# A change to a kernel

A Trainium2 kernel in Tile for eight cores. Each change is traced through the code before it is run; then its result is given, and at the end why.

## The inputs

From the reference program:

~~~python
kernel_name = 'mk_adaln_d1_jaxref_r4_f8030c'
_drawn_inputs = setup_float32
def setup_float32(seed: int=0):
    np.random.seed(seed)
    _w = jnp.asarray
    def _L0_attn_setup():
        import jax, jax.numpy as jnp
        import numpy as np
        BATCH, SEQ, D_MODEL, D_STATE = (4, 1024, 512, 256)
        key = jax.random.key(0)
        kx, kb, kc = jax.random.split(key, 3)
        x = jax.random.normal(kx, (BATCH, SEQ, D_MODEL), dtype=jnp.float32)
        B = jax.random.normal(kb, (D_STATE, D_MODEL), dtype=jnp.float32) * 0.01
        C = jax.random.normal(kc, (D_MODEL, D_STATE), dtype=jnp.float32) * 0.01
        D = jnp.zeros((D_MODEL,), dtype=jnp.float32)
        return {'x': x, 'B': B, 'C': C, 'D': D}
    _L0_attn_in = _L0_attn_setup()
    def _L0_ffn_setup():
        import jax, jax.numpy as jnp
        import numpy as np
        E = 8
        K = 2
        DIM = 512
        INTER = 352
        N_SHARED = 2
        STD = 0.02
        key = jax.random.key(0)
        ks = jax.random.split(key, 9)
        B, S = (2, 512)
        return {'x': jax.random.normal(ks[0], (B, S, DIM), dtype=jnp.float32), 'gate_w': jax.random.normal(ks[1], (E, DIM), dtype=jnp.float32) * STD, 'router_bias': jnp.zeros((E,), dtype=jnp.float32), 'W1': jax.random.normal(ks[2], (E, DIM, INTER), dtype=jnp.float32) * STD, 'W3': jax.random.normal(ks[3], (E, DIM, INTER), dtype=jnp.float32) * STD, 'W2': jax.random.normal(ks[4], (E, INTER, DIM), dtype=jnp.float32) * STD, 'sw1': jax.random.normal(ks[5], (N_SHARED * INTER, DIM), dtype=jnp.float32) * STD, 'sw3': jax.random.normal(ks[6], (N_SHARED * INTER, DIM), dtype=jnp.float32) * STD, 'sw2': jax.random.normal(ks[7], (DIM, N_SHARED * INTER), dtype=jnp.float32) * STD}
    _L0_ffn_in = _L0_ffn_setup()
    _L0_c = _w((lambda *s: np.random.randn(*s).astype(np.float32) * 0.05)(1, 512))
    _L0_wmod = _w((lambda *s: np.random.randn(*s).astype(np.float32) * 0.05)(512, 6 * 512) * 512 ** (-0.5))
    _d = {'L0_attn_x': _L0_attn_in['x'], 'L0_attn_B': _L0_attn_in['B'], 'L0_attn_C': _L0_attn_in['C'], 'L0_attn_D': _L0_attn_in['D'], 'L0_ffn_gate_w': _L0_ffn_in['gate_w'], 'L0_ffn_router_bias': _L0_ffn_in['router_bias'], 'L0_ffn_W1': _L0_ffn_in['W1'], 'L0_ffn_W3': _L0_ffn_in['W3'], 'L0_ffn_W2': _L0_ffn_in['W2'], 'L0_ffn_sw1': _L0_ffn_in['sw1'], 'L0_ffn_sw3': _L0_ffn_in['sw3'], 'L0_ffn_sw2': _L0_ffn_in['sw2'], 'L0_c': _L0_c, 'L0_wmod': _L0_wmod}
    _x0 = _d['L0_attn_x']
    _d['L0_attn_x'] = jax.random.normal(jax.random.fold_in(jax.random.key(0), 1), (1, 2048, 512), dtype=_x0.dtype)
    del _x0
    return _d
def setup_float32(seed=0):
    import zlib
    import numpy as np
    out = dict(_drawn_inputs(seed))
    spreads = {'L0_attn_D': (0.0, 0.325), 'L0_ffn_router_bias': (0.0, 0.8)}
    factors = {'L0_attn_B': 6.532,
     'L0_attn_C': 6.521,
     'L0_ffn_gate_w': 8.0,
     'L0_ffn_W1': 7.96,
     'L0_ffn_W3': 7.806,
     'L0_ffn_W2': 7.794,
     'L0_ffn_sw1': 3.999,
     'L0_ffn_sw3': 3.911,
     'L0_ffn_sw2': 3.904}
    for name, (base, spread) in spreads.items():
        noise = np.random.default_rng([zlib.crc32(name.encode()), seed]).standard_normal(out[name].shape)
        drawn = base * np.exp(spread * noise) if base else spread * noise
        out[name] = jnp.asarray(drawn.astype(out[name].dtype))
    for name, factor in factors.items():
        out[name] = (out[name] * factor).astype(out[name].dtype)
    return out
def setup_inputs():
    return {k: jnp.asarray(v).astype(jnp.bfloat16) for k, v in setup_float32(0).items()}
~~~

## The kernel

This version passes the check below. Lines that stand in the diff are not repeated here, as marked.

~~~python
from concourse import mybir
import concourse.bass as bass
BF = mybir.dt.bfloat16
F32 = mybir.dt.float32
I32 = mybir.dt.int32
ACT = mybir.ActivationFunctionType
ALU = mybir.AluOpType
PE = mybir.EngineType.PE
G8 = [list(range(8))]
T = 256
D = 512
E = 8
HID = 352
SH = 704
MO = (0, 128, 224)
def input_shard_spec():
    every = ("core_a", "core_b", "hbm")
    return {"L0_attn_x": (None, every, None), "L0_wmod": (None, every)}
def kernel(tc, ins, outs):
    nc = tc.nc
    v, s, g, pe = nc.vector, nc.scalar, nc.gpsimd, nc.tensor
# ... lines 22 to 87 stand in the diff
        s.activation(sg[:], c_sb[:], ACT.Sigmoid)
# ... lines 89 to 221 stand in the diff
        maskb = K.tile([128, 2, E], BF, name="maskb")
        gates = K.tile([128, 2, E], F32, name="gates")
        gateb = K.tile([128, 2, E], BF, name="gateb")
        den = K.tile([128, 2], F32, name="den")
        posm = K.tile([128, 2, E], F32, name="posm")
        posb = K.tile([128, 2, E], BF, name="posb")
# ... lines 228 to 391 stand in the diff
~~~

## The check

Each version is built for the chip and then run in the instruction-level simulator with its race detector on. The run must end, and the outputs must be finite and agree with the reference within bounds. A version can fail by a data race, a semaphore race, a deadlock, NaN or inf, wrong values, a read of memory that it has not written, or a refusal by the build. The simulator fills memory that was never written with NaN and refuses most reads of bytes that still belong to an earlier tile. Tile gives a tile its slot at its first write; tiles of one tag take their slots in the order in which the code first writes them, while other ready work may be reordered; a deadlock over slots is found when the kernel is built.

## Change 1, to the kernel above

~~~diff
--- before.py
+++ after.py
@@ -22,66 +22,54 @@
     out = outs[0]
     with (
         tc.sbuf_pool(name="keep", bufs=1) as K,
-        tc.sbuf_pool(name="work", bufs=3) as W,
+        tc.sbuf_pool(name="work", bufs=4) as W,
+        tc.psum_pool(name="ps", bufs=1) as PS,
     ):
-        p1_cm = tc.sbuf_pool(name="first", bufs=1)
-        P1 = p1_cm.__enter__()
-        ps_cm = tc.psum_pool(name="ps", bufs=8)
-        PS = ps_cm.__enter__()
-        def bank(shape, dt=F32):
-            return PS.tile(shape, dt, name="bank", tag="bank")
+        banks = [PS.tile([128, 512], F32, name=f"bank{i}") for i in range(8)]
+        def f2(i):
+            return banks[i][:].rearrange("p (i f) -> p i f", i=2)
+        def b4(i):
+            return banks[i][:].bitcast(BF).rearrange("p (c f) -> p c f", c=4)
         c_sb = K.tile([128, 4], BF, name="c_sb")
-        wm = P1.tile([128, 4, 384], BF, name="wm")
-        x_sb = P1.tile([128, 2, D], BF, name="x_sb")
-        b_sb = P1.tile([128, 2, D], BF, name="b_sb")
-        cc_sb = P1.tile([128, 4, 256], BF, name="cc_sb")
-        d_sb = K.tile([128, 4], BF, name="d_sb")
-        gw_sb = P1.tile([8, D], BF, name="gw_sb")
+        wm = K.tile([128, 4, 384], BF, name="wm")
+        x_sb = K.tile([128, 2, D], BF, name="x_sb")
+        b_sb = K.tile([128, 2, D], BF, name="b_sb")
+        cc_sb = K.tile([128, 4, 256], BF, name="cc_sb")
+        d_row = K.tile([4, 128], BF, name="d_row")
+        gw_sb = K.tile([8, D], BF, name="gw_sb")
         rb_bc = K.tile([128, E], BF, name="rb_bc")
-        sw1 = P1.tile([128, 6, D], BF, name="sw1")
-        sw3 = P1.tile([128, 6, D], BF, name="sw3")
-        sw2 = P1.tile([128, 4, SH], BF, name="sw2")
+        sw1 = K.tile([128, 6, D], BF, name="sw1")
+        sw3 = K.tile([128, 6, D], BF, name="sw3")
+        sw2 = K.tile([128, 4, SH], BF, name="sw2")
         w1 = [K.tile([128, 4, HID], BF, name=f"w1_{e}") for e in range(E)]
         w3 = [K.tile([128, 4, HID], BF, name=f"w3_{e}") for e in range(E)]
         w2 = [K.tile([128, 3, D], BF, name=f"w2_{e}") for e in range(E)]
-        nc.sync.dma_start(out=wm[:], in_=ins["L0_wmod"][:, :].rearrange("(p k) n -> p k n", k=4))
-        s.dma_start(out=c_sb[:], in_=ins["L0_c"][0].rearrange("(p k) -> p k", k=4))
-        nc.sync.dma_start(out=x_sb[:], in_=ins["L0_attn_x"][0].rearrange("(a p) d -> p a d", p=128))
-        s.dma_start(out=b_sb[:], in_=ins["L0_attn_B"][:, :].rearrange("(a p) d -> p a d", p=128))
-        nc.sync.dma_start(out=cc_sb[:], in_=ins["L0_attn_C"][:, :].rearrange("(a p) d -> p a d", p=128))
-        s.dma_start(out=gw_sb[:], in_=ins["L0_ffn_gate_w"][:, :])
-        nc.sync.dma_start(out=d_sb[:], in_=ins["L0_attn_D"][:].rearrange("(c p) -> p c", p=128))
-        s.dma_start(out=rb_bc[:], in_=ins["L0_ffn_router_bias"][:].rearrange("(o e) -> o e", o=1).partition_broadcast(128) if False else ins["L0_ffn_router_bias"][:].unsqueeze(0).to_broadcast([128, E]))
-        for t, n in ((sw1, "L0_ffn_sw1"), (sw3, "L0_ffn_sw3")):
-            nc.sync.dma_start(out=t[:, 0:5, :], in_=ins[n][0:640, :].rearrange("(a p) d -> p a d", p=128))
-            nc.sync.dma_start(out=t[0:64, 5, :], in_=ins[n][640:704, :])
-        nc.sync.dma_start(out=sw2[:], in_=ins["L0_ffn_sw2"][:, :].rearrange("(a p) h -> p a h", p=128))
-        for e in range(E):
-            nc.sync.dma_start(out=w1[e][:], in_=ins["L0_ffn_W1"][e].rearrange("(c p) h -> p c h", p=128))
-            nc.sync.dma_start(out=w3[e][:], in_=ins["L0_ffn_W3"][e].rearrange("(c p) h -> p c h", p=128))
-        for e in range(E):
-            g.memset(w2[e][0:32, 2, :], 0.0)
-            nc.sync.dma_start(out=w2[e][:, 0:2, :], in_=ins["L0_ffn_W2"][e, 0:256, :].rearrange("(c p) d -> p c d", p=128))
-            nc.sync.dma_start(out=w2[e][32:128, 2, :], in_=ins["L0_ffn_W2"][e, 256:352, :])
         ident = K.tile([128, 128], BF, name="ident")
-        identf = P1.tile([128, 128], F32, name="identf")
         ones = K.tile([128, 128], BF, name="ones")
-        onesf = P1.tile([128, 128], F32, name="onesf")
-        d_f = K.tile([128, 4], F32, name="d_f")
-        v.tensor_copy(d_f[:], d_sb[:])
         upper = K.tile([128, 128], BF, name="upper")
         iota_r = K.tile([128, 256], BF, name="iota_r")
         iota_c = K.tile([128, 2], F32, name="iota_c")
         mhalf = K.tile([128, 2], F32, name="mhalf")
+        warm = K.tile([128, 2], F32, name="warm")
+        s.dma_start(out=c_sb[:], in_=ins["L0_c"][0].rearrange("(p k) -> p k", k=4))
+        nc.sync.dma_start(out=wm[:], in_=ins["L0_wmod"][:, :].rearrange("(p k) n -> p k n", k=4))
+        v.memset(warm[:], 0.0)
+        s.activation(warm[:, 0:1], warm[:, 1:2], ACT.Sigmoid)
+        nc.sync.dma_start(out=x_sb[:], in_=ins["L0_attn_x"][0].rearrange("(a p) d -> p a d", p=128))
+        nc.sync.dma_start(out=b_sb[:], in_=ins["L0_attn_B"][:, :].rearrange("(a p) d -> p a d", p=128))
+        nc.sync.dma_start(out=cc_sb[:], in_=ins["L0_attn_C"][:, :].rearrange("(a p) d -> p a d", p=128))
+        s.dma_start(out=gw_sb[:], in_=ins["L0_ffn_gate_w"][:, :])
+        s.dma_start(out=d_row[:], in_=ins["L0_attn_D"][:].rearrange("(c p) -> c p", p=128))
+        s.dma_start(out=rb_bc[:], in_=ins["L0_ffn_router_bias"][:].unsqueeze(0).to_broadcast([128, E]))
+        v.memset(ident[:], 0.0)
+        g.affine_select(out=ident[:], in_=ident[:], compare_op=ALU.not_equal, fill=1.0, base=0, pattern=[[-1, 128]], channel_multiplier=1)
         v.memset(ones[:], 1.0)
-        v.memset(onesf[:], 1.0)
         v.memset(mhalf[:], -0.5)
-        g.memset(identf[:], 0.0)
-        g.affine_select(out=identf[:], in_=identf[:], compare_op=ALU.not_equal, fill=1.0, base=0, pattern=[[-1, 128]], channel_multiplier=1)
-        v.tensor_copy(ident[:], identf[:])
         g.affine_select(out=upper[:], in_=ones[:], compare_op=ALU.is_gt, fill=0.0, base=0, pattern=[[1, 128]], channel_multiplier=-1)
         g.iota(iota_r[:], pattern=[[1, 256]], base=1, channel_multiplier=0, allow_small_or_imprecise_dtypes=True)
         g.iota(iota_c[:], pattern=[[128, 2]], base=1, channel_multiplier=1, allow_small_or_imprecise_dtypes=True)
+        for e in range(E):
+            v.memset(w2[e][0:32, 2, :], 0.0)
         sg = K.tile([128, 4], F32, name="sg")
         scf = K.tile([128, 4], F32, name="scf")
         sc = K.tile([128, 4, 2], BF, name="sc")
@@ -89,133 +77,209 @@
         v.tensor_tensor(scf[:], sg[:], c_sb[:], ALU.mult)
         v.tensor_copy(sc[:, :, 0], scf[:])
         v.tensor_tensor(sc[:, :, 1], scf[:], sc[:, :, 0], ALU.subtract)
-        mp = bank([128, 3, 2])
+        mp = banks[0][:, 0:6].rearrange("p (q i) -> p q i", i=2)
         for q in range(3):
             for k in range(4):
                 pe.matmul(mp[:, q, :], wm[:, k, q * 128:(q + 1) * 128], sc[:, k, :], start=(k == 0), stop=(k == 3))
         mine = K.tile([128, 3], F32, name="mine")
         mods = K.tile([128, 8, 3], F32, name="mods")
-        v.tensor_reduce(mine[:], mp[:], mybir.AxisListType.X, ALU.add)
+        got = v.tensor_reduce(mine[:], mp[:], mybir.AxisListType.X, ALU.add)
         with tc.collective(replica_groups=G8, shared_outs=[mods[:]], sems=1) as cc:
             (recv,) = cc.sems
             inc = cc.remote_dma_broadcast_einops(mods[:], mine[:], remote_sem=recv, repeat="R p f -> S p R f")
             cc.wait_inc(recv, inc, acquire=[mods[:]])
+        def stats(src, j, st, mv, rstd, nmr):
+            v.bn_stats(st[:, j, :], src)
+            v.bn_aggr(mv[:, j, :], st[:, j, :])
+            v.tensor_scalar(rstd[:, j:j + 1], mv[:, j, 1:2], 1e-5, None, ALU.add)
+            g.tensor_tensor(rstd[:, j:j + 1], rstd[:, j:j + 1], mhalf[:, j:j + 1], ALU.pow)
+            v.scalar_tensor_tensor(nmr[:, j:j + 1], mv[:, j, 0:1], -1.0, rstd[:, j:j + 1], ALU.mult, ALU.mult)
+        def norm(src, j, mv, rstd, nmr, full, hi, lo):
+            v.tensor_scalar(hi[:, j, :], src, mv[:, j, 0:1], rstd[:, j:j + 1], ALU.subtract, ALU.mult)
+            s.activation(full[:, j, :], src, ACT.Identity, bias=nmr[:, j:j + 1], scale=rstd[:, j:j + 1])
+            return v.tensor_tensor(lo[:, j, :], full[:, j, :], hi[:, j, :], ALU.subtract)
+        st1 = K.tile([128, 2, 6], F32, name="st1")
+        mv1 = K.tile([128, 2, 2], F32, name="mv1")
+        rs1 = K.tile([128, 2], F32, name="rs1")
+        nm1 = K.tile([128, 2], F32, name="nm1")
+        xf = K.tile([128, 2, D], F32, name="xf")
+        xhi = K.tile([128, 2, D], BF, name="xhi")
+        xlo = K.tile([128, 2, D], BF, name="xlo")
+        for j in range(2):
+            stats(x_sb[:, j, :], j, st1, mv1, rs1, nm1)
+        for j in range(2):
+            hold = norm(x_sb[:, j, :], j, mv1, rs1, nm1, xf, xhi, xlo)
+        def after(dma, inst):
+            tc.add_manual_dep(dma.ins, inst.ins.name, mybir.DependencyInfo(mybir.DependencyClass.Sync, mybir.DependencyReason.DATA), reason="the broadcast first")
+        first = True
+        for t, n in ((sw1, "L0_ffn_sw1"), (sw3, "L0_ffn_sw3")):
+            q = nc.sync.dma_start(out=t[:, 0:5, :], in_=ins[n][0:640, :].rearrange("(a p) d -> p a d", p=128))
+            if first:
+                after(q, hold)
+                first = False
+            nc.sync.dma_start(out=t[0:64, 5, :], in_=ins[n][640:704, :])
+        nc.sync.dma_start(out=sw2[:], in_=ins["L0_ffn_sw2"][:, :].rearrange("(a p) h -> p a h", p=128))
+        for e in range(E):
+            nc.sync.dma_start(out=w1[e][:], in_=ins["L0_ffn_W1"][e].rearrange("(c p) h -> p c h", p=128))
+            nc.sync.dma_start(out=w3[e][:], in_=ins["L0_ffn_W3"][e].rearrange("(c p) h -> p c h", p=128))
+        for e in range(E):
+            nc.sync.dma_start(out=w2[e][:, 0:2, :], in_=ins["L0_ffn_W2"][e, 0:256, :].rearrange("(c p) d -> p c d", p=128))
+            nc.sync.dma_start(out=w2[e][32:128, 2, :], in_=ins["L0_ffn_W2"][e, 256:352, :])
+        def flip(i, src, js=(0, 1)):
+            pt = b4(i)
+            for j in js:
+                for c in range(4):
+                    pe.transpose(pt[:, c, j * 128:(j + 1) * 128], src[:, j, c * 128:(c + 1) * 128], ident[:])
+            return pt
+        bT = K.tile([128, 4, 256], BF, name="bT")
+        s.copy(bT[:], flip(1, b_sb))
+        cT = K.tile([128, 2, D], BF, name="cT")
+        pt = banks[2][:].bitcast(BF).rearrange("p (n d) -> p n d", n=2)
+        for n in range(2):
+            for c in range(4):
+                pe.transpose(pt[:, n, c * 128:(c + 1) * 128], cc_sb[:, c, n * 128:(n + 1) * 128], ident[:])
+        v.tensor_copy(cT[:], pt)
+        gwT = K.tile([128, 4, E], BF, name="gwT")
+        d_f = K.tile([128, 4], F32, name="d_f")
+        pt = banks[0][:, 16:64].bitcast(BF)
+        for c in range(4):
+            pe.transpose(pt[:, c * E:(c + 1) * E], gw_sb[:, c * 128:(c + 1) * 128], ident[0:8, 0:8])
+        v.tensor_copy(gwT[:], pt[:, 0:32].rearrange("p (c e) -> p c e", c=4))
+        pe.transpose(pt[:, 32:36], d_row[:], ident[0:4, 0:4])
+        v.tensor_copy(d_f[:], pt[:, 32:36])
+        dD = K.tile([128, 4, 128], BF, name="dD")
+        for c in range(4):
+            v.tensor_scalar(dD[:, c, :], ident[:], d_f[:, c:c + 1], None, ALU.mult)
+        xhiT = K.tile([128, 4, T], BF, name="xhiT")
+        xloT = K.tile([128, 4, T], BF, name="xloT")
+        xcT = K.tile([128, 4, T], BF, name="xcT")
+        s.copy(xhiT[:], flip(3, xhi))
+        v.tensor_copy(xloT[:], flip(4, xlo))
+        parts = (xhiT, xloT, xcT)
+        pr = f2(5)
+        def pre(i):
+            for n in range(2):
+                for c in range(4):
+                    pe.matmul(pr[:, n, :], bT[:, c, n * 128:(n + 1) * 128], parts[i][:, c, :], start=(i == 0 and c == 0), stop=(i == 2 and c == 3), skip_group_check=True)
+        def skip(i):
+            for j in range(2):
+                for c in range(4):
+                    pe.matmul(banks[6 + j][:, c * 128:(c + 1) * 128], parts[i][:, c, j * 128:(j + 1) * 128], dD[:, c, :], start=(i == 0 and c == 0), stop=False, skip_group_check=True)
+        for i in range(2):
+            pre(i)
+        for i in range(2):
+            skip(i)
         m6 = mods[:].rearrange("p r f -> p (r f)").rearrange("p (j c) -> p j c", c=4)
-        one_c = K.tile([128, 2, 4], F32, name="one_c")
+        for c in range(4):
+            if c % 2 == 0:
+                v.tensor_scalar(xcT[:, c, :], xhiT[:, c, :], m6[:, 1, c:c + 1], m6[:, 0, c:c + 1], ALU.mult, ALU.add)
+            else:
+                s.activation(xcT[:, c, :], xhiT[:, c, :], ACT.Identity, bias=m6[:, 0, c:c + 1], scale=m6[:, 1, c:c + 1])
+        pre(2)
+        skip(2)
         sgn = K.tile([128, 2, 4], F32, name="sgn")
         gab = K.tile([128, 2, 4], F32, name="gab")
-        v.tensor_scalar(one_c[:], m6[:, 1::3, :], 1.0, None, ALU.add)
+        gh = K.tile([128, 2, 2, 4], BF, name="gh")
         v.tensor_scalar(sgn[:], m6[:, 2::3, :], 0.0, 2.0, ALU.is_ge, ALU.mult)
         v.scalar_tensor_tensor(gab[:], m6[:, 2::3, :], -1.0, m6[:, 2::3, :], ALU.mult, ALU.max)
         v.tensor_scalar(gab[:], gab[:], 0.25, None, ALU.max)
         v.scalar_tensor_tensor(gab[:], sgn[:], -1.0, gab[:], ALU.add, ALU.mult)
-        def norm(src_j, j, stats, mv, rstd, full, hi, lo):
-            v.bn_stats(stats[:, j, :], src_j)
-            v.bn_aggr(mv[:, j, :], stats[:, j, :])
-            v.tensor_scalar(rstd[:, j:j + 1], mv[:, j, 1:2], 1e-5, None, ALU.add)
-            g.tensor_tensor(rstd[:, j:j + 1], rstd[:, j:j + 1], mhalf[:, j:j + 1], ALU.pow)
-            v.tensor_scalar(full[:, j, :], src_j, mv[:, j, 0:1], rstd[:, j:j + 1], ALU.subtract, ALU.mult)
-            s.copy(hi[:, j, :], full[:, j, :])
-            v.tensor_tensor(lo[:, j, :], full[:, j, :], hi[:, j, :], ALU.subtract)
-        def flip(dst, src, copy):
-            pt = bank([128, 4, T], BF)
-            for j in range(2):
-                for c in range(4):
-                    pe.transpose(pt[:, c, j * 128:(j + 1) * 128], src[:, j, c * 128:(c + 1) * 128], ident[:])
-            if dst is not None:
-                copy(dst[:], pt[:])
-            return pt
-        st1 = K.tile([128, 2, 6], F32, name="st1")
-        mv1 = K.tile([128, 2, 2], F32, name="mv1")
-        rs1 = K.tile([128, 2], F32, name="rs1")
-        xf = P1.tile([128, 2, D], F32, name="xf")
-        xhi = P1.tile([128, 2, D], BF, name="xhi")
-        xlo = P1.tile([128, 2, D], BF, name="xlo")
-        for j in range(2):
-            norm(x_sb[:, j, :], j, st1, mv1, rs1, xf, xhi, xlo)
-        bT = P1.tile([128, 4, 256], BF, name="bT")
-        flip(bT, b_sb, s.copy)
-        gwT = K.tile([128, 4, E], BF, name="gwT")
-        pt = bank([128, 4, E], BF)
-        for c in range(4):
-            pe.transpose(pt[:, c, :], gw_sb[:, c * 128:(c + 1) * 128], ident[0:8, 0:8])
-        v.tensor_copy(gwT[:], pt[:])
-        cT = P1.tile([128, 2, D], BF, name="cT")
-        pt = bank([128, 2, D], BF)
+        v.tensor_copy(gh[:, 0], gab[:])
+        v.tensor_tensor(gh[:, 1], gab[:], gh[:, 0], ALU.subtract)
+        g_bc = K.tile([128, 2, D], F32, name="g_bc")
+        def spread(i, bk):
+            for c in range(4):
+                for h in range(2):
+                    pe.matmul(banks[bk][:, c * 128:(c + 1) * 128], gh[:, h, i, c:c + 1].to_broadcast([128, 128]), ident[:], start=(h == 0), stop=(h == 1))
+            s.copy(g_bc[:, i, :], banks[bk][:])
+        spread(0, 1)
+        one_c = K.tile([128, 4], F32, name="one_c")
+        v.tensor_scalar(one_c[:], m6[:, 4, :], 1.0, None, ALU.add)
+        gmf = K.tile([128, 4, E], F32, name="gmf")
+        gm = K.tile([128, 2, 4, E], BF, name="gm")
+        sbp = K.tile([128, 2, 4], BF, name="sbp")
+        v.tensor_tensor(gmf[:], gwT[:], one_c[:].unsqueeze(2).to_broadcast([128, 4, E]), ALU.mult)
+        v.tensor_copy(gm[:, 0], gmf[:])
+        v.tensor_tensor(gm[:, 1], gmf[:], gm[:, 0], ALU.subtract)
+        v.tensor_copy(sbp[:, 0, :], m6[:, 3, :])
+        v.tensor_tensor(sbp[:, 1, :], m6[:, 3, :], sbp[:, 0, :], ALU.subtract)
+        stf = K.tile([128, 2, T], F32, name="stf")
+        shi = K.tile([128, 2, T], BF, name="shi")
+        slo = K.tile([128, 2, T], BF, name="slo")
         for n in range(2):
-            for c in range(4):
-                pe.transpose(pt[:, n, c * 128:(c + 1) * 128], cc_sb[:, c, n * 128:(n + 1) * 128], ident[:])
-        v.tensor_copy(cT[:], pt[:])
-        dD = P1.tile([128, 4, 128], BF, name="dD")
-        for c in range(4):
-            v.tensor_scalar(dD[:, c, :], ident[:], d_f[:, c:c + 1], None, ALU.mult)
-        xhiT = P1.tile([128, 4, T], BF, name="xhiT")
-        xloT = P1.tile([128, 4, T], BF, name="xloT")
-        xcT = P1.tile([128, 4, T], BF, name="xcT")
-        flip(xhiT, xhi, s.copy)
-        flip(xloT, xlo, v.tensor_copy)
-        def modulated(dst, src, mul, add):
-            for c in range(4):
-                if c % 2 == 0:
-                    v.tensor_scalar(dst[:, c, :], src[:, c, :], mul[:, c:c + 1], add[:, c:c + 1], ALU.mult, ALU.add)
-                else:
-                    s.activation(dst[:, c, :], src[:, c, :], ACT.Identity, bias=add[:, c:c + 1], scale=mul[:, c:c + 1])
-        modulated(xcT, xhiT, m6[:, 1, :], m6[:, 0, :])
-        parts = (xhiT, xloT, xcT)
-        g_bc = K.tile([128, 2, D], F32, name="g_bc")
-        dg = P1.tile([128, 2, 4, 128], F32, name="dg")
-        for i in range(2):
-            p = bank([128, D])
-            for c in range(4):
-                v.tensor_scalar(dg[:, i, c, :], identf[:], gab[:, i, c:c + 1], None, ALU.mult)
-                pe.matmul(p[:, c * 128:(c + 1) * 128], onesf[:], dg[:, i, c, :], start=True, stop=True)
-            s.copy(g_bc[:, i, :], p[:])
-        stf = P1.tile([128, 2, T], F32, name="stf")
-        shi = P1.tile([128, 2, T], BF, name="shi")
-        slo = P1.tile([128, 2, T], BF, name="slo")
-        for n in range(2):
-            p = bank([128, T])
-            for i in range(3):
-                for c in range(4):
-                    pe.matmul(p[:], bT[:, c, n * 128:(n + 1) * 128], parts[i][:, c, :], start=(i == 0 and c == 0), stop=(i == 2 and c == 3))
-            s.activation(stf[:, n, :], p[:], ACT.Tanh)
+            s.activation(stf[:, n, :], pr[:, n, :], ACT.Tanh)
             v.tensor_copy(shi[:, n, :], stf[:, n, :])
             v.tensor_tensor(slo[:, n, :], stf[:, n, :], shi[:, n, :], ALU.subtract)
         x1 = K.tile([128, 2, D], F32, name="x1")
         st2 = K.tile([128, 2, 6], F32, name="st2")
         mv2 = K.tile([128, 2, 2], F32, name="mv2")
         rs2 = K.tile([128, 2], F32, name="rs2")
-        x2f = P1.tile([128, 2, D], F32, name="x2f")
-        x2hi = P1.tile([128, 2, D], BF, name="x2hi")
-        x2lo = P1.tile([128, 2, D], BF, name="x2lo")
-        for j in range(2):
-            p = bank([128, D])
+        nm2 = K.tile([128, 2], F32, name="nm2")
+        x2f = xf
+        x2hi = xhi
+        x2lo = xlo
+        for j in range(2):
+            for n in range(2):
+                for i, st in enumerate((shi, slo)):
+                    pe.matmul(banks[6 + j][:], st[:, n, j * 128:(j + 1) * 128], cT[:, n, :], start=False, stop=(i == 1 and n == 1), skip_group_check=True)
+        spread(1, 2)
+        for j in range(2):
+            v.tensor_tensor(x1[:, j, :], banks[6 + j][:], g_bc[:, 0, :], ALU.mult)
+            v.tensor_tensor(x1[:, j, :], x1[:, j, :], x_sb[:, j, :], ALU.add)
+            stats(x1[:, j, :], j, st2, mv2, rs2, nm2)
+            norm(x1[:, j, :], j, mv2, rs2, nm2, x2f, x2hi, x2lo)
+        swT = []
+        it = 0
+        SWB = (1, 2, 3, 4)
+        for i, t in enumerate((sw1, sw3)):
+            tT = K.tile([128, 4, SH], BF, name=f"swT{i}")
+            for c in range(4):
+                pt = banks[SWB[it % 4]][:].bitcast(BF)
+                for a in range(6):
+                    hp = 128 if a < 5 else 64
+                    pe.transpose(pt[:, a * 128:a * 128 + hp], t[0:hp, a, c * 128:(c + 1) * 128], ident[0:hp, 0:hp])
+                (v.tensor_copy if it % 2 else s.copy)(tT[:, c, :], pt[:, 0:SH])
+                it += 1
+            swT.append(tT)
+        sw2T = K.tile([128, 6, D], BF, name="sw2T")
+        for a in range(0, 6, 2):
+            pt = banks[SWB[it % 4]][:].bitcast(BF).rearrange("p (i d) -> p i d", i=2)
+            for i in range(2):
+                hp = 128 if a + i < 5 else 64
+                for c in range(4):
+                    pe.transpose(pt[0:hp, i, c * 128:(c + 1) * 128], sw2[:, c, (a + i) * 128:(a + i) * 128 + hp], ident[:])
+            if a < 4:
+                s.copy(sw2T[:, a:a + 2, :], pt)
+            else:
+                v.tensor_copy(sw2T[:, 4, :], pt[:, 0, :])
+                v.tensor_copy(sw2T[0:64, 5, :], pt[0:64, 1, :])
+            it += 1
+        h2T = K.tile([128, 4, T], BF, name="h2T")
+        x2hiT = xhiT
+        x2loT = xloT
+        pt = flip(5, x2hi)
+        for c in range(4):
+            if c % 2 == 0:
+                v.tensor_scalar(h2T[:, c, :], pt[:, c, :], one_c[:, c:c + 1], m6[:, 3, c:c + 1], ALU.mult, ALU.add)
+            else:
+                s.activation(h2T[:, c, :], pt[:, c, :], ACT.Identity, bias=m6[:, 3, c:c + 1], scale=one_c[:, c:c + 1])
+        v.tensor_copy(x2hiT[:], pt)
+        s.copy(x2loT[:], flip(6, x2lo))
+        scores = K.tile([128, 2, E], F32, name="scores")
+        lg = banks[0][:, 64:64 + 16].rearrange("p (j e) -> p j e", j=2)
+        for j in range(2):
             tj = slice(j * 128, (j + 1) * 128)
-            for i in range(3):
-                for c in range(4):
-                    pe.matmul(p[:, c * 128:(c + 1) * 128], parts[i][:, c, tj], dD[:, c, :], start=(i == 0 and c == 0), stop=False, skip_group_check=True)
-            for i, st in enumerate((shi, slo)):
-                for n in range(2):
-                    pe.matmul(p[:], st[:, n, tj], cT[:, n, :], start=False, stop=(i == 1 and n == 1), skip_group_check=True)
-            v.tensor_tensor(x1[:, j, :], p[:], g_bc[:, 0, :], ALU.mult)
-            v.tensor_tensor(x1[:, j, :], x1[:, j, :], x_sb[:, j, :], ALU.add)
-            norm(x1[:, j, :], j, st2, mv2, rs2, x2f, x2hi, x2lo)
-        h2T = K.tile([128, 4, T], BF, name="h2T")
-        x2hiT = P1.tile([128, 4, T], BF, name="x2hiT")
-        x2loT = P1.tile([128, 4, T], BF, name="x2loT")
-        x2cT = P1.tile([128, 4, T], BF, name="x2cT")
-        pt = flip(x2hiT, x2hi, s.copy)
-        modulated(h2T, pt, one_c[:, 1, :], m6[:, 3, :])
-        flip(x2loT, x2lo, v.tensor_copy)
-        modulated(x2cT, x2hiT, m6[:, 4, :], m6[:, 3, :])
-        parts2 = (x2hiT, x2loT, x2cT)
-        scores = K.tile([128, 2, E], F32, name="scores")
-        p = bank([128, 2, E])
-        for j in range(2):
-            for i in range(3):
-                for c in range(4):
-                    pe.matmul(p[:, j, :], parts2[i][:, c, j * 128:(j + 1) * 128], gwT[:, c, :], start=(i == 0 and c == 0), stop=(i == 2 and c == 3))
-        s.activation(scores[:], p[:], ACT.Sigmoid)
+            ops = []
+            for c in range(4):
+                ops += [(sbp[:, h, c:c + 1].to_broadcast([128, 128]), gwT[:, c, :]) for h in range(2)]
+            for c in range(4):
+                ops += [(x2hiT[:, c, tj], gm[:, 0, c, :]), (x2hiT[:, c, tj], gm[:, 1, c, :])]
+            for c in range(4):
+                ops += [(x2loT[:, c, tj], gm[:, 0, c, :])]
+            for q, (l, r) in enumerate(ops):
+                pe.matmul(lg[:, j, :], l, r, start=(q == 0), stop=(q == len(ops) - 1))
+        s.activation(scores[:], lg, ACT.Sigmoid)
+        s.activation(warm[:, 0:1], scores[:, 0, 0:1], ACT.Silu)
         sel = K.tile([128, 2, E], F32, name="sel")
         top = K.tile([128, 2, 8], F32, name="top")
         mask = K.tile([128, 2, E], F32, name="mask")
@@ -228,164 +292,157 @@
         v.tensor_tensor(sel[:], scores[:], rb_bc[:].unsqueeze(1).to_broadcast([128, 2, E]), ALU.add)
         for j in range(2):
             v.max(top[:, j, :], sel[:, j, :])
+        for j in range(2):
             v.tensor_scalar(mask[:, j, :], sel[:, j, :], top[:, j, 1:2], None, ALU.is_ge)
         v.tensor_copy(maskb[:], mask[:])
+        p = banks[0][:, 96:112].rearrange("p (j e) -> p j e", j=2)
+        pc = banks[0][:, 128:136]
+        for j in range(2):
+            pe.matmul(pc, ones[:], maskb[:, j, :], start=(j == 0), stop=(j == 1))
+        pe.matmul(p[:, 0, :], upper[:], maskb[:, 0, :], start=True, stop=True)
+        pe.matmul(p[:, 1, :], ones[:], maskb[:, 0, :], start=True, stop=False)
+        pe.matmul(p[:, 1, :], upper[:], maskb[:, 1, :], start=False, stop=True)
+        cnt = K.tile([1, 3, E], I32, name="cnt")
+        cntf = K.tile([1, 2, E], F32, name="cntf")
+        v.tensor_scalar(cnt[:, 0, :], pc[0:1, :], 1.0, None, ALU.max)
+        v.scalar_tensor_tensor(posm[:], p, 1.0, mask[:], ALU.add, ALU.mult)
+        for i, lim in enumerate((0.0, 128.0)):
+            v.tensor_scalar(cntf[:, i, :], pc[0:1, :], lim, 255.0, ALU.is_gt, ALU.mult)
+        v.tensor_scalar(cnt[:, 1:3, :], cntf[:], 1.0, None, ALU.add)
+        v.tensor_copy(posb[:], posm[:])
         v.tensor_tensor(gates[:], scores[:], mask[:], ALU.mult)
         v.tensor_reduce(den[:], gates[:], mybir.AxisListType.X, ALU.add)
         v.tensor_scalar(den[:], den[:], 1e-12, None, ALU.max)
         v.reciprocal(den[:], den[:])
         for j in range(2):
             v.tensor_scalar(gateb[:, j, :], gates[:, j, :], den[:, j:j + 1], None, ALU.mult)
-        p = bank([128, 2, E])
-        pe.matmul(p[:, 0, :], upper[:], maskb[:, 0, :], start=True, stop=True)
-        pe.matmul(p[:, 1, :], ones[:], maskb[:, 0, :], start=True, stop=False)
-        pe.matmul(p[:, 1, :], upper[:], maskb[:, 1, :], start=False, stop=True)
-        v.scalar_tensor_tensor(posm[:], p[:], 1.0, mask[:], ALU.add, ALU.mult)
-        v.tensor_copy(posb[:], posm[:])
-        pc = bank([128, E])
-        for j in range(2):
-            pe.matmul(pc[:], ones[:], maskb[:, j, :], start=(j == 0), stop=(j == 1))
-        cnt = K.tile([1, 2, E], I32, name="cnt")
-        cntf = K.tile([1, E], F32, name="cntf")
-        v.tensor_scalar(cnt[:, 0, :], pc[0:1, :], 1.0, None, ALU.max)
-        v.tensor_scalar(cntf[:], pc[0:1, :], 128.0, 255.0, ALU.is_gt, ALU.mult)
-        v.tensor_scalar(cnt[:, 1, :], cntf[:], 1.0, None, ALU.add)
-        _, regs = nc.values_load_multi_w_load_instructions(
-            cnt[:].rearrange("o a e -> o (a e)"), engines=(PE,), min_val=1, max_val=256,
-            skip_runtime_bounds_check_because="clamped to 1..256 on the Vector engine: a count of 256 tokens, or 1 / 256")
-        n_sh, y_sh = [], []
-        for e in range(E):
-            a, b = pe.shape_register(e), pe.shape_register(E + e)
-            pe.move_shape([a, b], [[(1, regs[e])], [(1, regs[E + e])]])
-            n_sh.append(a)
-            y_sh.append(b)
-        PT = K.tile([128, 2, E, 256], BF, name="PT")
-        for e in range(E):
-            for j in range(2):
-                v.tensor_scalar(PT[:, j, e, :], iota_r[:], posm[:, j, e:e + 1], None, ALU.is_equal)
-        posbc = P1.tile([128, E, T], BF, name="posbc")
-        for e2 in range(4):
-            p = bank([128, 2, T])
-            for i in range(2):
-                for j in range(2):
-                    pe.matmul(p[:, i, j * 128:(j + 1) * 128], posb[:, j, 2 * e2 + i:2 * e2 + i + 1].to_broadcast([128, 128]), ident[:], start=True, stop=True)
-            s.copy(posbc[:, 2 * e2:2 * e2 + 2, :], p[:])
-        S = K.tile([128, 2, E, T], BF, name="S")
-        for j in range(2):
-            v.tensor_scalar(S[:, j], posbc[:], iota_c[:, j:j + 1], None, ALU.is_equal)
-        gslot = K.tile([128, E, 2], F32, name="gslot")
-        p = bank([128, E, 2])
-        for e in range(E):
-            for j in range(2):
-                for i in range(2):
-                    pe.matmul(p[:, e, j:j + 1], PT[:, i, e, j * 128:(j + 1) * 128], gateb[:, i, e:e + 1], start=(i == 0), stop=(i == 1))
-        v.tensor_copy(gslot[:], p[:])
         h2 = K.tile([128, 2, D], BF, name="h2")
-        pt = bank([128, 2, D], BF)
+        pt = banks[7][:].bitcast(BF).rearrange("p (j d) -> p j d", j=2)
         for j in range(2):
             for c in range(4):
                 pe.transpose(pt[:, j, c * 128:(c + 1) * 128], h2T[:, c, j * 128:(j + 1) * 128], ident[:])
-        v.tensor_copy(h2[:], pt[:])
-        swT = []
-        for i, t in enumerate((sw1, sw3)):
-            tT = P1.tile([128, 4, SH], BF, name=f"swT{i}")
-            for c in range(4):
-                pt = bank([128, SH], BF)
-                for a in range(6):
-                    hp = 128 if a < 5 else 64
-                    pe.transpose(pt[:, a * 128:a * 128 + hp], t[0:hp, a, c * 128:(c + 1) * 128], ident[0:hp, 0:hp])
-                (v.tensor_copy if c % 2 else s.copy)(tT[:, c, :], pt[:])
-            swT.append(tT)
-        sw2T = K.tile([128, 6, D], BF, name="sw2T")
-        for a in range(6):
-            hp = 128 if a < 5 else 64
-            pt = bank([128, D], BF)
-            for c in range(4):
-                pe.transpose(pt[0:hp, c * 128:(c + 1) * 128], sw2[:, c, a * 128:a * 128 + hp], ident[:])
-            (v.tensor_copy if a % 2 else s.copy)(sw2T[0:hp, a, :], pt[0:hp, :])
+        s.copy(h2[:], pt)
         ss = K.tile([128, 6, T], BF, name="ss")
         for a in range(6):
             hp = 128 if a < 5 else 64
-            p = bank([128, 2, T])
+            p = f2(1 + a)
             for i in range(2):
                 for c in range(4):
                     pe.matmul(p[0:hp, i, :], swT[i][:, c, a * 128:a * 128 + hp], h2T[:, c, :], start=(c == 0), stop=(c == 3))
             sl = W.tile([128, T], BF, name="sl")
             s.activation(sl[0:hp, :], p[0:hp, 0, :], ACT.Silu)
             v.tensor_tensor(ss[0:hp, a, :], sl[0:hp, :], p[0:hp, 1, :], ALU.mult)
-        ps_cm.__exit__(None, None, None)
-        p1_cm.__exit__(None, None, None)
-        p2_cm = tc.sbuf_pool(name="second", bufs=1, reuse_waits="tile")
-        P2 = p2_cm.__enter__()
-        se = [P2.tile([128, 3, 256], BF, name=f"se{e}") for e in range(E)]
-        ps_cm = tc.psum_pool(name="psa", bufs=1, reuse_waits="tile")
-        PS = ps_cm.__enter__()
-        pg = [PS.tile([128, 2, 256], F32, name=f"pg{i}") for i in range(4)]
-        ph = [PS.tile([128, 2, 256], F32, name=f"ph{i}") for i in range(4)]
-        for p in pg + ph:
-            v.memset(p[:], 0.0)
-        it = 0
+        _, regs = nc.values_load_multi_w_load_instructions(
+            cnt[:].rearrange("o a e -> o (a e)"), engines=(PE,), min_val=1, max_val=256,
+            skip_runtime_bounds_check_because="clamped to 1..256 on the Vector engine: a count of 256 tokens, or 1 / 256")
+        shp = []
+        for i in range(3 * E):
+            a = pe.shape_register(i)
+            pe.move_shape([a], [[(1, regs[i])]])
+            shp.append(a)
+        n_sh, y_sh = shp[0:E], (shp[E:2 * E], shp[2 * E:])
+        PT = K.tile([128, 2, E, 256], BF, name="PT")
         for e in range(E):
-            hg = W.tile([128, 4, 256], BF, name="hg")
+            for j in range(2):
+                v.tensor_scalar(PT[:, j, e, :], iota_r[:], posm[:, j, e:e + 1], None, ALU.is_equal)
+        accs = (7, 0)
+        def shared2(dh):
+            for a in range(6):
+                hp = 128 if a < 5 else 64
+                for t in range(2):
+                    pe.matmul(f2(accs[dh])[:, t, :], ss[0:hp, a, t * 128:(t + 1) * 128], sw2T[0:hp, a, dh * 256:dh * 256 + 256], start=(a == 0), stop=False, skip_group_check=True)
+        posbc = xf[:].rearrange("p j d -> p (j d)").bitcast(BF).rearrange("p (e t) -> p e t", e=E)
+        for e2 in range(4):
+            p = f2(1 + e2)
+            for i in range(2):
+                for j in range(2):
+                    pe.matmul(p[:, i, j * 128:(j + 1) * 128], posb[:, j, 2 * e2 + i:2 * e2 + i + 1].to_broadcast([128, 128]), ident[:], start=True, stop=True)
+            s.copy(posbc[:, 2 * e2:2 * e2 + 2, :], p)
+        S = K.tile([128, 2, E, T], BF, name="S")
+        gslot = K.tile([128, E, 2], F32, name="gslot")
+        se = []
+        for t in (sw1, sw3):
+            flat = t[:].rearrange("p a d -> p (a d)")
+            se += [flat[:, i * 768:(i + 1) * 768].rearrange("p (m n) -> p m n", m=3) for i in range(4)]
+        hgs = {}
+        M = {"it": 0}
+        def gather(e):
+            hg = hgs[e] = W.tile([128, 4, 256], BF, name="hg")
             for c2 in range(2):
-                p = pg[2 * (e % 2) + c2]
+                p = f2(2 * (e % 2) + c2)
                 for i in range(2):
                     c = 2 * c2 + i
                     for j in range(2):
                         pe.matmul(p[:, i, :].shape_from_register(n_sh[e]), h2[:, j, c * 128:(c + 1) * 128], PT[:, j, e, :].shape_from_register(n_sh[e]), start=(j == 0), stop=(j == 1))
-                (v.tensor_copy if c2 else s.copy)(hg[:, 2 * c2:2 * c2 + 2, :], p[:])
+                (v.tensor_copy if c2 else s.copy)(hg[:, 2 * c2:2 * c2 + 2, :], p)
+        def expand(e):
+            hg = hgs[e]
             for m in range(3):
-                p = ph[it % 4]
-                it += 1
+                p = f2(4 + M["it"] % 3)
+                M["it"] += 1
                 for i, w in enumerate((w1, w3)):
                     for c in range(4):
                         pe.matmul(p[:, i, :].shape_from_register(n_sh[e]), w[e][:, c, MO[m]:MO[m] + 128], hg[:, c, :].shape_from_register(n_sh[e]), start=(c == 0), stop=(c == 3))
                 sl = W.tile([128, 256], BF, name="sl")
                 s.activation(sl[:], p[:, 0, :], ACT.Silu)
                 v.tensor_tensor(se[e][:, m, :], sl[:], p[:, 1, :], ALU.mult)
-        ps_cm.__exit__(None, None, None)
-        ps_cm = tc.psum_pool(name="psb", bufs=1, reuse_waits="tile")
-        PS = ps_cm.__enter__()
-        py = [[PS.tile([128, 256], F32, name=f"py{i}{j}") for j in range(2)] for i in range(2)]
-        for i in range(2):
-            v.memset(py[i][1][:], 0.0)
-        for dh in range(2):
+        with tc.manual_schedule(engines={PE}):
+            shared2(0)
+            gather(0)
+            for e in range(E):
+                if e + 1 < E:
+                    gather(e + 1)
+                expand(e)
+                if e == 3:
+                    p = banks[7][:, 0:16]
+            shared2(1)
+        for j in range(2):
+            v.tensor_scalar(S[:, j], posbc, iota_c[:, j:j + 1], None, ALU.is_equal)
+        ys = {}
+        YB = (2, 3, 4, 5, 6)
+        def contract(dh, e):
             ds = slice(dh * 256, dh * 256 + 256)
-            acc = [PS.tile([128, 256], F32, name=f"acc{dh}{t}") for t in range(2)]
-            for a in range(6):
-                hp = 128 if a < 5 else 64
+            y = ys[dh, e] = W.tile([128, 2, 256], BF, name="y")
+            p = f2(YB[(dh * E + e) % len(YB)])
+            for j in range(2):
+                for k in range(3):
+                    pe.matmul(p[:, j, :].shape_from_register(y_sh[j][e]), se[e][:, k, j * 128:(j + 1) * 128], w2[e][:, k, ds].shape_from_register(y_sh[j][e]), start=(k == 0), stop=(k == 2))
+                if j:
+                    v.tensor_scalar(y[:, j, :], p[:, j, :], gslot[:, e, j:j + 1], None, ALU.mult)
+                else:
+                    s.activation(y[:, j, :], p[:, j, :], ACT.Copy, scale=gslot[:, e, j:j + 1])
+        def combine(dh, e):
+            y = ys.pop((dh, e))
+            for j in range(2):
                 for t in range(2):
-                    pe.matmul(acc[t][:], ss[0:hp, a, t * 128:(t + 1) * 128], sw2T[0:hp, a, ds], start=(a == 0), stop=False, skip_group_check=True)
-            for e in range(E):
-                y = W.tile([128, 2, 256], BF, name="y")
-                for j in range(2):
-                    p = py[e % 2][j]
-                    for k in range(3):
-                        rhs = w2[e][:, k, ds]
-                        o = p[:]
-                        if j:
-                            rhs, o = rhs.shape_from_register(y_sh[e]), o.shape_from_register(y_sh[e])
-                        pe.matmul(o, se[e][:, k, j * 128:(j + 1) * 128], rhs, start=(k == 0), stop=(k == 2))
-                    if j:
-                        v.tensor_scalar(y[:, j, :], p[:], gslot[:, e, j:j + 1], None, ALU.mult)
-                    else:
-                        s.activation(y[:, j, :], p[:], ACT.Copy, scale=gslot[:, e, j:j + 1])
-                for j in range(2):
-                    for t in range(2):
-                        rhs, o = y[:, j, :], acc[t][:]
-                        if j:
-                            rhs, o = rhs.shape_from_register(y_sh[e]), o.shape_from_register(y_sh[e])
-                        pe.matmul(o, S[:, j, e, t * 128:(t + 1) * 128], rhs, start=False, stop=(e == 7 and j == 1), skip_group_check=True)
-            fin = P2.tile([128, 2, 256], BF, name=f"fin{dh}")
+                    pe.matmul(f2(accs[dh])[:, t, :].shape_from_register(y_sh[j][e]), S[:, j, e, t * 128:(t + 1) * 128], y[:, j, :].shape_from_register(y_sh[j][e]), start=False, stop=(e == 7 and j == 1), skip_group_check=True)
+        def send(dh):
+            ds = slice(dh * 256, dh * 256 + 256)
+            fin = K.tile([128, 2, 256], BF, name=f"fin{dh}")
             for t in range(2):
                 tmp = W.tile([128, 256], F32, name="tmp")
-                v.tensor_tensor(tmp[:], acc[t][:], g_bc[:, 1, ds], ALU.mult)
+                v.tensor_tensor(tmp[:], f2(accs[dh])[:, t, :], g_bc[:, 1, ds], ALU.mult)
                 v.tensor_tensor(fin[:, t, :], tmp[:], x1[:, t, ds], ALU.add)
-            every = P2.tile([128, 8, 2, 256], BF, name=f"every{dh}")
+            every = K.tile([128, 8, 2, 256], BF, name=f"every{dh}")
             with tc.collective(replica_groups=G8, shared_outs=[every[:]], sems=1) as cc:
                 (recv,) = cc.sems
                 inc = cc.remote_dma_broadcast_einops(every[:], fin[:], remote_sem=recv, repeat="R p t f -> S p R t f")
                 cc.wait_inc(recv, inc, acquire=[every[:]])
             nc.sync.dma_start(out=out[0, :, ds].rearrange("(r t p) d -> p (r t) d", r=8, p=128), in_=every[:].rearrange("p r t d -> p (r t) d"))
-        ps_cm.__exit__(None, None, None)
-        p2_cm.__exit__(None, None, None)
+        with tc.manual_schedule(engines={PE}):
+            p = banks[1][:, 0:16].rearrange("p (e j) -> p e j", j=2)
+            for e in range(E):
+                for j in range(2):
+                    for i in range(2):
+                        pe.matmul(p[:, e, j:j + 1], PT[:, i, e, j * 128:(j + 1) * 128], gateb[:, i, e:e + 1], start=(i == 0), stop=(i == 1))
+            v.tensor_copy(gslot[:], p)
+            steps = [(dh, e) for dh in range(2) for e in range(E)]
+            AHEAD = 3
+            for st in steps[:AHEAD]:
+                contract(*st)
+            for i, st in enumerate(steps):
+                if i + AHEAD < len(steps):
+                    contract(*steps[i + AHEAD])
+                combine(*st)
+                if st[1] == E - 1:
+                    send(st[0])
~~~

### Trace

1. The diff, in order.
   - Pools: "work" goes from 3 to 4 buffers. "first", "second" and the rotating PSUM tags are replaced by "keep" and eight fixed bank tiles `banks[0..7]`.
   - Loads: D is loaded as `d_row` [4,128]. The w2 memsets move to the Vector engine. Shared and expert weight loads move behind `hold`.
   - First norm: adds `nmr` and an Identity activation; bT, cT, gwT and d_f use banks 0 to 2.
   - State path: `pre` accumulates two halves in bank 5; `skip` accumulates in banks 6 and 7.
   - Gain broadcast uses bf16 pairs `gh` in banks 1 and 2. The router folds its modulation into `gm` and `sbp`, in bank 0.
   - Shared transposes use banks 1 to 4, `ss` banks 1 to 6, h2 bank 7.
   - Experts: `gather` uses banks 0 to 3, `expand` banks 4 to 6, `contract` banks 2 to 6, accumulators banks 7 and 0. The memsets of `pg`, `ph` and `py` disappear. `se` aliases sw1 and sw3; `posbc` aliases xf.

2. SBUF space, since all tiles are now kept.
   - Inputs: wm 3072, x/b/cc 6144, gw 1024, sw1/sw3/sw2 17920, w1/w3/w2 69632; sum 97792.
   - Constants 1280, xf/xhi/xlo 8192, bT/cT 4096, dD 1024, three transposes 6144, g_bc 4096, stf/shi/slo 4096, x1 4096; sum 130816.
   - swT 11264, sw2T 6144, h2T/h2 4096, ss 3072, PT and S 16384, fin 2048, every 16384; sum 190208.
   - Work: 4 × (512 + 2048 + 1024 + 1024) = 18432, giving 208640.
   - The small tiles at 32-byte padding add about 2208: 210848 against about 208 KiB. It fits, if narrowly.

3. The new operands. `d_row` is transposed with `ident[0:4, 0:4]` into bf16 columns 32 to 35 of `pt`, the view of `banks[0][:, 16:64]`, clear of gwT's 0 to 31. `gh[...].to_broadcast([128, 128])` is a bf16 stationary operand with step 0 along the free dimension; its partitions still come from dim 0. The pow runs on GpSimd over SBUF only. No PSUM operand reaches GpSimd. Nothing illegal is visible.

4. Slots of "y". `AHEAD = 3`: contracts 0, 1, 2 run, then contract 3 precedes combine 0, so y0 to y3 are live in 4 slots. At i = 12 contract 15 is the last, and y12 to y15 are live. `hg` has two live at once. No cycle appears here.

5. Do the aliases have earlier readers left? `se` views 4 × 768 elements of 3072 in sw1 and sw3, and the transposes into swT read those tiles first; the dependency is on the same tile. `posbc` overwrites xf after `norm` for x2 last reads it: 4096 bytes equal 8 × 256 × 2. Both are ordered by ordinary tile tracking.

6. `skip` on bank 6: `start=(i == 0 and c == 0)` occurs once in the bank, at columns 0 to 127. Blocks c = 1 to 3 find clear bits and overwrite, then trips i = 1, 2 and the cT products add. That is the first legal idiom of the PSUM page.

7. `pre` on bank 5 differs. `pr = f2(5)` has n = 0 in columns 0 to 255 and n = 1 in 256 to 511 of one bank, and `start=(i == 0 and c == 0)` fires for each n.
   - pre(0), n = 0: c = 0 starts, c = 1 to 3 add; columns 0 to 255 hold B·xhi.
   - pre(0), n = 1: c = 0 starts again. The Trainium skill's PSUM page states that such a first matmul clears the written-bits of the whole 2 KiB bank over the quadrants written, so the bits of 0 to 255 are cleared too.
   - pre(1), n = 0, c = 0: no start, bits clear, so it overwrites. The xhi product is lost for n = 0; only xlo and xc remain.
   The removed code took `p = bank([128, T])` per n, one bank each. The main term of half the state is gone: B has spread about 0.065, so a sum over 512 is about 1.5 before tanh. The result is finite and wrong.

8. `shared2(dh)` has the same shape. For a = 0, t = 0 starts in `f2(accs[dh])[:, 0, :]` and t = 1 starts in the same bank, clearing t = 0's bits; a = 1, t = 0 overwrites. The a = 0 share of token tile 0 is lost. Later combines add without a start. The removed code gave each `acc` its own tile.

9. Which banks are fully written before the partial matmuls, now that the memsets are gone? `gather(0)` takes `p = f2(2 * (e % 2) + c2)`, banks 0 and 1. The matmuls write only `p[:, i, :].shape_from_register(n_sh[e])`, that is n columns of each 256. Then `(v.tensor_copy if c2 else s.copy)(hg[:, 2 * c2:2 * c2 + 2, :], p)` reads all 512 columns.
   - Bank 1: `ss` at a = 0 writes all of it. Stale but finite.
   - Bank 0: mp writes columns 0 to 5, gwT and d_f lie in 16 to 63, `lg` in 64 to 79, the positions in 96 to 111, `pc` in 128 to 135. flip, spread, SWB, `f2(1 + a)`, h2 and posbc name banks 1 to 7 only. `shared2(0)` goes to bank 7, and `shared2(1)` reaches bank 0 only after all gathers.
   So before gather(0) columns 136 to 511 of bank 0 have never been written.

10. Could n cover them? `n_sh` is the count of core-local tokens of expert 0 among 256 tokens choosing 2 of 8. The minimum written is 1 column; complete coverage needs n = 256, every token choosing expert 0. Otherwise columns max(n, 136) to 255, and 256 + n to 511, are still the NaN fill when s.copy reads them. A start matmul clears bits, not data, so it does not fill them.

11. Does the NaN reach an output? `expand` reads `hg[:, c, :].shape_from_register(n_sh[e])`, only the n real columns, and its own banks 4 to 6 were covered by earlier flips and `ss`. The stale se columns stay finite. The NaN therefore stops in hg, but it is read from PSUM and written to SBUF on the way. The banks of `contract`, 2 to 6, hold finite old data; no NaN there.

12. Remaining places. The PE manual order contracts into bank 2 while bank 1 holds gslot's sums; these are disjoint banks. `p = banks[7][:, 0:16]` under `e == 3` issues nothing. The `after` edge runs from hold to a later DMA, with no cycle.

13. Weighing. Two accumulation faults (steps 7 and 8) give finite wrong values on every schedule, and are seen when outputs are compared. The unwritten part of bank 0 is met earlier, during the run, at the first gather's copy, as NaN entering hg. Where the run stops on NaN on the way, that comes first; a run that only judged outputs would show wrong values. The forecast is NaN on the way, with wrong values as the close second and an unwritten-read report as the alternative naming.

Verdict before the run: it produces NaN or inf (chance of passing: 6 in 100).

### Result

The version read memory that it had not written, or went out of bounds.

~~~text
concourse.bass_interp.WorkerFailure: Worker process crashed during simulation: 1 (exit code 1), 2 (exit code 1), 3 (exit code 1), 4 (exit code 1), 5 (exit code 1), 6 (exit code 1), 7 (exit code 1), 8 (exit code 1)
Worker 1 raised RuntimeError: Attempt to read data for psum tensor bank0_103 (id: 1) accessed memory that's partially uninitialized
(The other workers' errors are in this exception's `raised`, and on stderr.)
~~~

## Trying a fix

Step 9 found it: the refused psum tensor bank0_103 is banks[0], whose columns 136 to 511 have no complete writer before gather(0) copies all 512. A memset supplies them before mp. Steps 7 and 8 named two further faults; one start per bank mends both.

~~~diff
--- before.py
+++ after.py
@@ -55,4 +55,5 @@
         nc.sync.dma_start(out=wm[:], in_=ins["L0_wmod"][:, :].rearrange("(p k) n -> p k n", k=4))
         v.memset(warm[:], 0.0)
+        v.memset(banks[0][:], 0.0)
         s.activation(warm[:, 0:1], warm[:, 1:2], ACT.Sigmoid)
         nc.sync.dma_start(out=x_sb[:], in_=ins["L0_attn_x"][0].rearrange("(a p) d -> p a d", p=128))
@@ -161,5 +162,5 @@
             for n in range(2):
                 for c in range(4):
-                    pe.matmul(pr[:, n, :], bT[:, c, n * 128:(n + 1) * 128], parts[i][:, c, :], start=(i == 0 and c == 0), stop=(i == 2 and c == 3), skip_group_check=True)
+                    pe.matmul(pr[:, n, :], bT[:, c, n * 128:(n + 1) * 128], parts[i][:, c, :], start=(i == 0 and n == 0 and c == 0), stop=(i == 2 and c == 3), skip_group_check=True)
         def skip(i):
             for j in range(2):
@@ -351,5 +352,5 @@
                 hp = 128 if a < 5 else 64
                 for t in range(2):
-                    pe.matmul(f2(accs[dh])[:, t, :], ss[0:hp, a, t * 128:(t + 1) * 128], sw2T[0:hp, a, dh * 256:dh * 256 + 256], start=(a == 0), stop=False, skip_group_check=True)
+                    pe.matmul(f2(accs[dh])[:, t, :], ss[0:hp, a, t * 128:(t + 1) * 128], sw2T[0:hp, a, dh * 256:dh * 256 + 256], start=(a == 0 and t == 0), stop=False, skip_group_check=True)
         posbc = xf[:].rearrange("p j d -> p (j d)").bitcast(BF).rearrange("p (e t) -> p e t", e=E)
         for e2 in range(4):
~~~

The memset writes every column of bank 0 before its first use; banks 1 to 7 are already covered by full flips, transposes or sums. With one start per bank, the second half of bank 5, 7 or 0 finds clear bits and overwrites, and later products add. No SBUF is added. The risk left is rounding near a routing tie. Chance of passing: 77 in 100.

The patched version passed the check.

The pass confirms the three hunks together; the patched version was not run on a chip. No run tested a hunk alone, so the start edits are backed by the PSUM rule and the code, not by a separate failure. They cure the lost sums. The memset only defines columns whose copied values the experts never use, and puts one write to bank 0 before `mp`. Nothing of the change is given up.

## Why change 1 failed

The deciding rule is the check's own: a read of PSUM bytes that nothing has written is refused, whether or not the values are used later. Before the change, `for p in pg + ph: v.memset(p[:], 0.0)` covered the tiles that the gather and expand matmuls write in part, and `v.memset(py[i][1][:], 0.0)` those of the partly written contract results.

For this read the code settles the chip: `expand` takes `hg[:, c, :].shape_from_register(n_sh[e])`, so the undefined tail is never consumed.

The trace in hindsight. The cause was right, but the outcome named first was not. Steps 9 and 10 decided it.

Step 11 is false in "it is read from PSUM and written to SBUF on the way"; the message shows the read refused. Step 13 is false likewise in "The forecast is NaN on the way"; it listed the unwritten read only as "the alternative naming".

Steps 7 and 8 stand by the PSUM page. Their effect on the outputs was not seen, since the failing version crashed before its outputs were compared, and the patched version has both mended.

To carry over. When rotating PSUM tiles become fixed banks and their memsets go, check for each bank that earlier writes cover every column a full-width copy reads after register-shaped matmuls. Then count the start matmuls per bank and 32-partition quadrant while a group there is still open, since a second one clears the open group's written-bits.
